# A change to a kernel

A Trainium2 kernel in raw Bass. Each change is traced through the code before it is run; then its result is given, and at the end why.

## The inputs

From the reference program:

~~~python
kernel_name = 'mk_conv_seq_d1_conv_nhwc128_78db3b'
~~~

The reference program's inputs, by name, type and shape:

~~~text
x: float32 [32, 56, 56, 128]
L0_conv_g1: float32 [128]
L0_conv_b1: float32 [128]
L0_conv_w_qkv: float32 [128, 384]
L0_conv_b_qkv: float32 [384]
L0_conv_w_proj: float32 [128, 128]
L0_conv_b_proj: float32 [128]
L0_conv_rel_table: float32 [169, 4]
L0_conv_g2: float32 [128]
L0_conv_b2: float32 [128]
L0_conv_w_fc1: float32 [128, 512]
L0_conv_b_fc1: float32 [512]
L0_conv_w_fc2: float32 [512, 128]
L0_conv_b_fc2: float32 [128]
~~~

## The kernel

This version passes the check below. Parts that the changes do not touch are left out, as marked.

~~~python
from contextlib import ExitStack
import numpy as np
import concourse.bass as bass
from concourse import mybir
F32 = mybir.dt.float32
ALU = mybir.AluOpType
ACT = mybir.ActivationFunctionType
AX_X = mybir.AxisListType.X
ROWS = COLS = 56
C = 128
HEADS = 4
HD = C // HEADS
WIN = 7
SHIFT = 3
N = WIN * WIN
HIDDEN = 4 * C
CHUNKS = HIDDEN // C
WINDOWS = COLS // WIN
PAIRS = WINDOWS // 2
HALF = 64
BANDS = 2
BAND = WINDOWS * N
STEP_ROWS = BANDS * WIN
STEPS = ROWS // STEP_ROWS
TOK = BANDS * COLS
TILES = WIN
STEP = TILES * TOK
IMG = ROWS * COLS
WHOLE = WINDOWS - 1
HEAD = WIN - SHIFT
FIRST = 4
HALVES = ((0, FIRST), (FIRST, TILES))
LOADS = [2, 2, 2, 3]
SCALE = float(HD) ** -0.5
EPS = 1e-5
PER_QKVO = 8
O_USE = (0, 1)
Q_USE, K_USE, V_USE = (2, 5), (3, 6), (4, 7)
BEFORE_STEP_0 = 6
class At:
    def __init__(self, img, s, attn=True, nxt=True, mlp=True):
        self.img, self.s = img, s
        self.attn, self.nxt, self.mlp = attn, nxt, mlp
    def count(self, per, k, d=0):
        return self.img * (STEPS * per) + ((self.s + d) * per + k)
    def slot(self, d=0):
        return (self.s + d) % STEPS
    def image(self, d=0):
        return self.img + (self.s + d) // STEPS
def wait(eng, sem, value):
    if isinstance(value, int) and value <= 0:
        return
    eng.wait_ge(sem, value)
def run_steps(eng, images, step):
    step(At(-1, STEPS - 1, attn=False, mlp=False))
    for s in range(STEPS):
        step(At(0, s, mlp=s > 0))
    if images > 2:
        with eng.Fori(1, images - 1) as img:
            for s in range(STEPS):
                step(At(img, s))
    for s in range(STEPS):
        step(At(images - 1, s, nxt=s < STEPS - 1))
    step(At(images, 0, attn=False, nxt=False))
def swin_block(nc, x, g1, b1, w_qkv, b_qkv, w_proj, b_proj, rel_flipped, g2, b2, w_fc1, b_fc1, w_fc2,
               b_fc2, mask, out):
    images = x.shape[0]
    with ExitStack() as ctx:
        def sb(name, shape, dt=F32):
            return ctx.enter_context(nc.sbuf_tensor(name, shape, dt))
        def sem(name):
            return ctx.enter_context(nc.semaphore(name))
        x_in = sb("x_in", [TOK, STEPS, TILES, C])
        stream = sb("stream", [TOK, STEPS, TILES, C])
        xn1 = sb("xn1", [TOK, TILES, C])
# ... lines 76 to 82 left out
        ve1 = sb("ve1", [TOK, TILES])
        ve2 = sb("ve2", [TOK, TILES])
        rstd1 = sb("rstd1", [TOK, TILES])
# ... lines 86 to 91 left out
        hT = sb("hT", [C, CHUNKS, STEP])
# ... lines 93 to 115 left out
        bias_h = sb("bias_h", [C, CHUNKS])
# ... lines 117 to 122 left out
        minus_half = sb("minus_half", [TOK, TILES])
        ident = sb("ident", [128, 128])
        psum = ctx.enter_context(nc.psum_tensor("psum", [128, 8, 512], F32))
        S_BANK, QKVO_BANK, TOK_BANK = 0, 4, 6
# ... lines 127 to 136 left out
        kd_filled = [sem(f"kd_filled{i}") for i in range(BANDS)]
# ... lines 138 to 142 left out
        var1_ready = sem("var1_ready")
        xn1_ready = sem("xn1_ready")
        scores_biased = sem("scores_biased")
        max_done = sem("max_done")
        scores_shifted = sem("scores_shifted")
        sum_done = sem("sum_done")
        inv_ready = sem("inv_ready")
        residual_added = sem("residual_added")
# ... lines 151 to 155 left out
        out_added = sem("out_added")
        x_biased = sem("x_biased")
        rstd1_ready = sem("rstd1_ready")
        probs_normed = sem("probs_normed")
        rstd2_ready = sem("rstd2_ready")
        x1_biased = sem("x1_biased")
        xT_made = sem("xT_made")
        qkvo_made = sem("qkvo_made")
        scores_made = sem("scores_made")
        probsT_made = sem("probsT_made")
        proj_made = sem("proj_made")
        x2T_made = sem("x2T_made")
        fc1_made = sem("fc1_made")
        fc2_made = sem("fc2_made")
        xT_copied = sem("xT_copied")
        qkvo_copied = sem("qkvo_copied")
        exp_done = sem("exp_done")
        probsT_copied = sem("probsT_copied")
        x2T_copied = sem("x2T_copied")
        gelu_done = sem("gelu_done")
        def qkvo_psum(use):
            return psum[:, QKVO_BANK + use % 2, :]
        def scores_psum(band):
            b = psum[:, S_BANK + 2 * band:S_BANK + 2 * band + 2, 0:2 * HEADS * N]
            return b.rearrange("p b (a n) -> p b a n", a=2)
        def tok_psum(use):
            return psum[:, TOK_BANK + use % 2, :]
        def qkvo_count(at, use, d=0):
            return at.count(PER_QKVO, BEFORE_STEP_0 + use + 1, d)
        X2T, FC1, FC2A, XT, FC2B, PROJ = 0, 2, 10, 11, 13, 14
        def token_pieces(s, dram, img, tile):
            pieces = []
            for band in range(BANDS):
                row = STEP_ROWS * s + WIN * band + SHIFT
                whole = min(WIN, ROWS - row)
                for first, t0, t1 in ((row, 0, whole), (0, whole, WIN)):
                    if t0 < t1:
                        rows = dram[img, first * COLS:(first + t1 - t0) * COLS, :]
                        pieces.append((rows.rearrange("(t p) c -> p t c", p=COLS),
                                       tile[COLS * band:COLS * (band + 1), t0:t1, :]))
            assert len(pieces) == LOADS[s]
            return pieces
        def dma_count(s, img):
            return img * (16 * LOADS[s]) + 16 * LOADS[s]
        def load_rel(eng, half):
            eng.wait_ge(rel_cleared, 1)
            for ni in range(WIN):
                for nj in range(WIN):
                    p = HALF * half + WIN * ni + nj
                    i0, j0 = WIN - 1 - ni, WIN - 1 - nj
                    eng.dma_start(rel[p:p + 1, :, :].rearrange("p h (i j) -> p h i j", i=WIN),
                                  rel_flipped[:, :, i0:i0 + WIN, j0:j0 + WIN]).then_inc(rel_loaded, 16)
        block = ctx.enter_context(nc.Block())
        @block.sync
        def _(sp):
            def load(img, s):
                for src, dst in token_pieces(s, x, img, x_in[:, s, :, :]):
                    sp.dma_start(dst, src).then_inc(x_loaded[s], 16)
            def store(img, s):
                for dst, src in token_pieces(s, out, img, stream[:, s, :, :]):
                    sp.dma_start(dst, src).then_inc(out_stored[s], 16)
            load(0, 0)
            for dst, src in ((wqkv[:, :], w_qkv), (vecs[:, 0:1], g1), (vecs[:, 1:2], b1), (vecs[:, 2:3], g2),
                             (vecs[:, 3:4], b2), (bqkv[:, :], b_qkv), (wproj[:, :], w_proj),
                             (wfc1_raw[:, :], w_fc1), (bfc1[:, :], b_fc1),
                             (wfc2[:, :, :], w_fc2.rearrange("(k p) n -> p k n", p=C)),
                             (brow_proj_in[:, :], b_proj.to_broadcast([TOK, C])),
                             (brow_fc2[:, :], b_fc2.to_broadcast([TOK, C])),
                             (mask_sb[:, :, :, :], mask)):
                sp.dma_start(dst, src).then_inc(weights_loaded, 16)
            load_rel(sp, 0)
            for s in range(1, STEPS):
                load(0, s)
            def fill_kd(at, band):
                wait(sp, qkvo_copied, qkvo_count(at, K_USE[band]))
                wait(sp, scores_made, at.count(2, band + 1))
                for h in range(HEADS):
                    rows = slice(HD * h, HD * (h + 1))
                    sp.dma_start(kd[rows, band, h, :], kT[rows, band, :]).then_inc(kd_filled[band], 16)
            def step(at):
                if at.attn and not (isinstance(at.img, int) and at.img == images - 1):
                    wait(sp, xn1_ready, at.count(2, 2))
                    wait(sp, x_biased, at.count(1, 1))
                    load(at.image(STEPS), at.slot())
                if at.mlp:
                    wait(sp, out_added, at.count(2, 2, -1))
                    store(at.image(-1), at.slot(-1))
                if at.nxt:
                    fill_kd(at, 0)
                    fill_kd(at, 1)
            run_steps(sp, images, step)
            for s in range(STEPS):
                sp.wait_ge(out_stored[s], dma_count(s, images - 1))
        @block.gpsimd
        def _(pool):
            pool.memset(ident[:, :], 0.0).then_inc(ident_zeroed, 1)
            pool.wait_ge(ident_zeroed, 1)
            pool.affine_select(out=ident[:, :], in_=ident[:, :], compare_op=ALU.not_equal, fill=1.0, base=0,
                               pattern=[[-1, 128]], channel_multiplier=1).then_inc(ident_ready, 1)
            pool.memset(minus_half[:, :], -0.5).then_inc(consts_ready, 1)
            pool.wait_ge(consts_ready, 2)
            pool.wait_ge(weights_loaded, 13 * 16)
            def step(at):
                if at.nxt:
                    wait(pool, x_loaded[at.slot(1)], dma_count(at.slot(1), at.image(1)))
                    before = at.image(1) - 1
                    wait(pool, out_stored[at.slot(1)],
                         0 if isinstance(before, int) and before < 0 else dma_count(at.slot(1), before))
                    pool.tensor_tensor(stream[:, at.slot(1), :, :], x_in[:, at.slot(1), :, :],
                                       brow_proj[:, :].unsqueeze(1).to_broadcast([TOK, TILES, C]),
                                       ALU.add).then_inc(x_biased, 1)
                    wait(pool, var1_ready, at.count(1, 1, 1))
                    pool.tensor_tensor(rstd1[:, :], ve1[:, :], minus_half[:, :], ALU.pow).then_inc(rstd1_ready, 1)
                if at.attn:
                    for band in range(BANDS):
                        wait(pool, inv_ready, at.count(2, band + 1))
                        p = probs[:, band, :, :, 0:N].rearrange("p a h m -> p (a h) m")
                        r = row_inv[:, band, :, :].rearrange("p a h -> p (a h)")
                        pool.tensor_tensor(p, p, r.unsqueeze(2).to_broadcast([128, PAIRS * HEADS, N]),
                                           ALU.mult).then_inc(probs_normed, 1)
                    wait(pool, var2_ready, at.count(1, 1))
                    pool.tensor_tensor(rstd2[:, :], ve2[:, :], minus_half[:, :], ALU.pow).then_inc(rstd2_ready, 1)
                    wait(pool, xn2_ready, at.count(2, 2))
                    pool.tensor_tensor(stream[:, at.slot(), :, :], stream[:, at.slot(), :, :],
                                       brow_fc2[:, :].unsqueeze(1).to_broadcast([TOK, TILES, C]),
                                       ALU.add).then_inc(x1_biased, 1)
            run_steps(pool, images, step)
        @block.scalar
        def _(act):
            load_rel(act, 1)
            act.wait_ge(weights_ready, 1)
            act.wait_ge(consts_ready, 2)
            def columns_shifted(image, windows, copy):
                last = windows[:, WHOLE, :, :]
                copy(image[:, :, SHIFT:SHIFT + WHOLE * WIN].rearrange("c i (w j) -> c w i j", j=WIN),
                     windows[:, 0:WHOLE, :, :])
                copy(image[:, :, COLS - HEAD:COLS], last[:, :, 0:HEAD])
                return copy(image[:, :, 0:SHIFT], last[:, :, HEAD:WIN])
            def exp(at, band, d=0):
                wait(act, scores_shifted, at.count(2, band + 1, d))
                wait(act, probsT_made, at.count(4, 2 * band + 2, d - 1))
                act.activation(probs[:, band, :, :, 0:N].rearrange("p a h m -> p (a h) m"),
                               scores[:, band, :, :, :].rearrange("p a h m -> p (a h) m"), ACT.Exp).then_inc(exp_done, 1)
            def copy_probsT(at, band):
                for f in range(2):
                    wait(act, probsT_made, at.count(4, 2 * band + f + 1))
                    act.activation(probsT[:, band, 2 * f:2 * f + 2, :, :].rearrange("p a q n -> p (a q n)"),
                                   psum[:, S_BANK + 2 * band + f, :], ACT.Copy).then_inc(probsT_copied, 1)
            def copy_o(at, band):
                use = O_USE[band]
                wait(act, qkvo_made, qkvo_count(at, use))
                windows = qkvo_psum(use)[:, 0:BAND].rearrange("c (w i j) -> c w i j", i=WIN, j=WIN)
                columns_shifted(oT[:, :, band, :], windows,
                                lambda image, win: act.activation(image, win, ACT.Copy)).then_inc(qkvo_copied, 1)
            def copy_x(h):
                t0, t1 = HALVES[h]
                for band in range(BANDS):
                    rows = tok_psum(XT + h)[:, 0:(t1 - t0) * TOK].rearrange("c (t b j) -> c t b j", b=BANDS, j=COLS)
                    windows = xT[:, band, :, :].rearrange("c w (i j) -> c w i j", j=WIN)
                    last = columns_shifted(rows[:, :, band, :], windows[:, :, t0:t1, :],
                                           lambda image, win: act.activation(win, image, ACT.Copy))
                return last
            def copy_qkv(at, band):
                wait(act, kd_filled[band], at.count(16 * HEADS, 16 * HEADS))
                for use, dst, bias in ((Q_USE[band], qT, bias_q), (K_USE[band], kT, bias_k)):
                    wait(act, qkvo_made, qkvo_count(at, use))
                    act.activation(dst[:, band, :], qkvo_psum(use)[:, 0:BAND], ACT.Identity,
                                   bias=bias[:, :]).then_inc(qkvo_copied, 1)
                use = V_USE[band]
                wait(act, qkvo_made, qkvo_count(at, use))
                for hp in range(2):
                    p = slice(HALF * hp, HALF * hp + N)
                    v = qkvo_psum(use)[p, :].rearrange("m (w q d) -> m w q d", w=WINDOWS, q=2)
                    last = act.activation(vd[p, band, :, :, hp, :], v, ACT.Copy)
                last.then_inc(qkvo_copied, 1)
            def step(at):
                if at.mlp:
                    for h, (t0, t1) in enumerate(HALVES):
                        wait(act, x2T_made, at.count(2, h + 1, -1))
                        act.activation(x2T[:, t0 * TOK:t1 * TOK], tok_psum(X2T + h)[:, 0:(t1 - t0) * TOK],
                                       ACT.Copy).then_inc(x2T_copied, 1)
                    for n in range(BANDS * CHUNKS):
                        band, chunk = divmod(n, CHUNKS)
                        wait(act, fc1_made, at.count(BANDS * CHUNKS, n + 1, -1))
                        act.activation(hT[:, chunk, band * BAND:(band + 1) * BAND], tok_psum(FC1 + n)[:, 0:BAND],
                                       ACT.Gelu, bias=bias_h[:, chunk:chunk + 1]).then_inc(gelu_done, 1)
                if at.attn:
                    exp(at, 1)
                    copy_probsT(at, 0)
                    copy_o(at, 0)
                    copy_probsT(at, 1)
                if at.nxt:
                    for h in range(2):
                        wait(act, xT_made, at.count(2, h + 1, 1))
                        copy_x(h).then_inc(xT_copied, 1)
                if at.attn:
                    copy_o(at, 1)
                if at.nxt:
                    copy_qkv(at, 0)
                    copy_qkv(at, 1)
                    exp(at, 0, 1)
            run_steps(act, images, step)
        @block.vector
        def _(dve):
# ... lines 360 to 375 left out
            dve.tensor_tensor(bias_v[:, :], made[:, 2:3], bqkv[:, 2:3], ALU.add)
            dve.tensor_tensor(bias_h[:, :], made[:, 3:3 + CHUNKS], bfc1[:, :], ALU.add).then_inc(bias_v_ready, 1)
            dve.wait_ge(bias_v_ready, 1)
            dve.tensor_copy(bias_v_wide[:, :], bias_v[:, 0:1].to_broadcast([C, TOK])).then_inc(bias_v_ready, 1)
# ... lines 380 to 388 left out
            def raw_stats(src, raw, t0, t1):
                for t in range(t0, t1):
                    last = dve.bn_stats(raw[:, t, :], src[:, t, :])
                return last
            def mean_var(raw, part, mean, ve, raw_done, parts_done, stats_done, ready, n):
                mean0, mean1 = raw[:, :, 1], raw[:, :, 4]
                wait(dve, raw_done, n)
                dve.tensor_tensor(part[:, 0, :], mean0, mean1, ALU.add)
                dve.tensor_tensor(part[:, 1, :], mean0, mean1, ALU.subtract)
                dve.scalar_tensor_tensor(part[:, 2, :], raw[:, :, 2], C * EPS, raw[:, :, 5], ALU.add,
                                         ALU.add).then_inc(parts_done, 1)
                wait(dve, parts_done, n)
                dve.tensor_scalar(mean[:, :], part[:, 0, :], 0.5, None, ALU.mult)
                dve.scalar_tensor_tensor(part[:, 3, :], part[:, 1, :], 0.25, part[:, 1, :], ALU.mult,
                                         ALU.mult).then_inc(stats_done, 1)
                wait(dve, stats_done, n)
                dve.scalar_tensor_tensor(ve[:, :], part[:, 2, :], 1.0 / C, part[:, 3, :], ALU.mult,
                                         ALU.add).then_inc(ready, 1)
            def normalise(dst, src, mean, rstd, ready):
                for t0, t1 in HALVES:
                    for t in range(t0, t1):
                        last = dve.tensor_scalar(dst[:, t, :], src[:, t, :], mean[:, t:t + 1], rstd[:, t:t + 1],
                                                 ALU.subtract, ALU.mult)
                    last.then_inc(ready, 1)
            def shift_scores(at, band, d=0):
                sc = scores[:, band, :, :, :].rearrange("p (b a) h m -> p b (a h m)", b=2)
                rows = scores[:, band, :, :, :].rearrange("p a h m -> p (a h) m")
                mx = row_max[:, band, :, :].rearrange("p a h -> p (a h)")
                last_band = int(at.s == STEPS - 1 and band == BANDS - 1)
                wait(dve, scores_made, at.count(2, band + 1, d))
                wait(dve, exp_done, at.count(2, band + 1, d - 1))
                dve.tensor_tensor(sc, scores_psum(band).rearrange("p b a n -> p b (a n)"),
                                  bias_rel[:, last_band, :, :, :].rearrange("p (b a) h m -> p b (a h m)", b=2),
                                  ALU.add).then_inc(scores_biased, 1)
                wait(dve, scores_biased, at.count(2, band + 1, d))
                dve.tensor_reduce(mx, rows, AX_X, ALU.max).then_inc(max_done, 1)
                wait(dve, max_done, at.count(2, band + 1, d))
                dve.tensor_tensor(rows, rows, mx.unsqueeze(2).to_broadcast([128, HEADS * PAIRS, N]),
                                  ALU.subtract).then_inc(scores_shifted, 1)
            def inverse_sums(at, band):
                p = probs[:, band, :, :, 0:N].rearrange("p a h m -> p (a h) m")
                s = row_sum[:, band, :, :].rearrange("p a h -> p (a h)")
                r = row_inv[:, band, :, :].rearrange("p a h -> p (a h)")
                wait(dve, exp_done, at.count(2, band + 1))
                dve.tensor_reduce(s, p, AX_X, ALU.add).then_inc(sum_done, 1)
                wait(dve, sum_done, at.count(2, band + 1))
                dve.reciprocal(r, s).then_inc(inv_ready, 1)
            def add_to_stream(slot, use, h):
                t0, t1 = HALVES[h]
                s = stream[:, slot, t0:t1, :].rearrange("p t c -> p (t c)")
                return dve.tensor_tensor(s, tok_psum(use)[0:TOK, 0:(t1 - t0) * C], s, ALU.add)
            def step(at):
                if at.attn:
                    inverse_sums(at, 0)
                if at.nxt:
                    wait(dve, x_loaded[at.slot(1)], dma_count(at.slot(1), at.image(1)))
                    wait(dve, xn1_ready, at.count(2, 2))
                    raw_stats(x_in[:, at.slot(1), :, :], raw1, 0, TILES).then_inc(raw1_done, 1)
                    mean_var(raw1, part1, mean1, ve1, raw1_done, parts1_done, stats1_done, var1_ready,
                             at.count(1, 1, 1))
                if at.attn:
                    shift_scores(at, 1)
                if at.nxt:
                    wait(dve, rstd1_ready, at.count(1, 1, 1))
                    wait(dve, xT_made, at.count(2, 2))
                    normalise(xn1, x_in[:, at.slot(1), :, :], mean1, rstd1, xn1_ready)
                if at.mlp:
                    wait(dve, x1_biased, at.count(1, 1, -1))
                    wait(dve, fc2_made, at.count(2, 1, -1))
                    add_to_stream(at.slot(-1), FC2A, 0).then_inc(out_added, 1)
                if at.attn:
                    inverse_sums(at, 1)
                if at.mlp:
                    wait(dve, fc2_made, at.count(2, 2, -1))
                    add_to_stream(at.slot(-1), FC2B, 1).then_inc(out_added, 1)
                if at.attn:
                    wait(dve, x_biased, at.count(1, 1))
                    for h in range(2):
                        wait(dve, proj_made, at.count(2, h + 1))
                        add_to_stream(at.slot(), PROJ + h, h).then_inc(residual_added, 1)
                    for h, (t0, t1) in enumerate(HALVES):
                        wait(dve, residual_added, at.count(2, h + 1))
                        last = raw_stats(stream[:, at.slot(), :, :], raw2, t0, t1)
                    last.then_inc(raw2_done, 1)
                    mean_var(raw2, part2, mean2, ve2, raw2_done, parts2_done, stats2_done, var2_ready, at.count(1, 1))
                    wait(dve, rstd2_ready, at.count(1, 1))
                    wait(dve, x2T_made, at.count(2, 2, -1))
                    normalise(xn2, stream[:, at.slot(), :, :], mean2, rstd2, xn2_ready)
                if at.nxt:
                    shift_scores(at, 0, 1)
            run_steps(dve, images, step)
        @block.tensor
        def _(pe):
# ... lines 482 to 490 left out
            pe.matmul(psum[0:TOK, QKVO_BANK + 1, 0:C], bias_v_wide[:, :], wproj[:, :], start=True,
                      stop=True).then_inc(brow_product, 1)
            pe.wait_ge(weights_ready, 2)
            pe.wait_ge(ident_ready, 1)
            pe.wait_ge(consts_ready, 2)
            def score_pair(band, pair):
                for w in range(2):
                    cols = slice((2 * pair + w) * N, (2 * pair + w + 1) * N)
                    last = pe.matmul(scores_psum(band)[HALF * w:HALF * w + N, pair // 2, pair % 2, :],
                                     qT[:, band, cols], kd[:, band, :, cols], start=True, stop=True)
                if pair == PAIRS - 1:
                    last.then_inc(scores_made, 1)
            def transpose_tiles(src, use, h):
                t0, t1 = HALVES[h]
                for t in range(t0, t1):
                    last = pe.transpose(tok_psum(use)[:, (t - t0) * TOK:(t - t0 + 1) * TOK], src[:, t, :],
                                        ident[0:TOK, 0:TOK])
                return last
            def transpose_probs(at, band):
                wait(pe, probs_normed, at.count(2, band + 1))
                for f in range(2):
                    for n in range(4):
                        pair, hq = 2 * f + n // 2, n % 2
                        last = pe.transpose(psum[:, S_BANK + 2 * band + f, 128 * n:128 * (n + 1)],
                                            probs[:, band, pair, 2 * hq:2 * hq + 2, :].rearrange("p h m -> p (h m)"),
                                            ident[:, :])
                    last.then_inc(probsT_made, 1)
            def attend(at, band):
                wait(pe, probsT_copied, at.count(4, 2 * band + 2))
                wait(pe, qkvo_copied, qkvo_count(at, V_USE[band], -1))
                for w in range(WINDOWS):
                    for hq in range(2):
                        last = pe.matmul(qkvo_psum(O_USE[band])[HALF * hq:HALF * (hq + 1), w * N:(w + 1) * N],
                                         vd[:, band, w, hq, :, :].rearrange("m p d -> m (p d)"),
                                         probsT[:, band, w // 2, hq, HALF * (w % 2):HALF * (w % 2) + N],
                                         start=True, stop=True)
                last.then_inc(qkvo_made, 1)
            def make_qk(at, band):
                wait(pe, xT_copied, at.count(2, 2, 1))
                for use, w in ((Q_USE[band], wq), (K_USE[band], wk)):
                    wait(pe, qkvo_copied, qkvo_count(at, use - 2))
                    pe.matmul(qkvo_psum(use)[:, 0:BAND], w[:, :], xT[:, band, :, :].rearrange("c w n -> c (w n)"),
                              start=True, stop=True).then_inc(qkvo_made, 1)
            def value_pair(band, pair):
                use = V_USE[band]
                for w in (2 * pair, 2 * pair + 1):
                    for hp in range(2):
                        last = pe.matmul(qkvo_psum(use)[HALF * hp:HALF * hp + N, w * HALF:(w + 1) * HALF],
                                         xT[:, band, w, :], wv[:, hp, :, :].rearrange("c q d -> c (q d)"),
                                         start=True, stop=True)
                if pair == PAIRS - 1:
                    last.then_inc(qkvo_made, 1)
            def project(at, h):
                t0, t1 = HALVES[h]
                for t in range(t0, t1):
                    last = pe.matmul(tok_psum(PROJ + h)[0:TOK, (t - t0) * C:(t - t0 + 1) * C],
                                     oT[:, t, :, :].rearrange("c b j -> c (b j)"), wproj[:, :], start=True, stop=True)
                last.then_inc(proj_made, 1)
            def make_hidden(at, n):
                band, chunk = divmod(n, CHUNKS)
                if n < 2:
                    wait(pe, x2T_copied, at.count(2, n + 1, -1))
                else:
                    wait(pe, gelu_done, at.count(BANDS * CHUNKS, n - 1, -1))
                pe.matmul(tok_psum(FC1 + n)[:, 0:BAND], wfc1[:, chunk * C:(chunk + 1) * C],
                          x2T[:, band * BAND:(band + 1) * BAND], start=True, stop=True).then_inc(fc1_made, 1)
            def make_out(at, use, h):
                t0, t1 = HALVES[h]
                for t in range(t0, t1):
                    for chunk in range(CHUNKS):
                        last = pe.matmul(tok_psum(use)[0:TOK, (t - t0) * C:(t - t0 + 1) * C],
                                         hT[:, chunk, t * TOK:(t + 1) * TOK], wfc2[:, chunk, :],
                                         start=chunk == 0, stop=chunk == CHUNKS - 1)
                last.then_inc(fc2_made, 1)
            def step(at):
                if at.mlp:
                    for h in range(2):
                        wait(pe, xn2_ready, at.count(2, h + 1, -1))
                        wait(pe, residual_added, at.count(2, h + 1, -1))
                        transpose_tiles(xn2, X2T + h, h).then_inc(x2T_made, 1)
                if at.attn:
                    wait(pe, kd_filled[1], at.count(16 * HEADS, 16 * HEADS))
                    wait(pe, probsT_copied, at.count(4, 4, -1))
                for n in range(CHUNKS):
                    if at.attn:
                        score_pair(1, n)
                    if at.mlp:
                        make_hidden(at, n)
                if at.mlp:
                    for n in range(CHUNKS, BANDS * CHUNKS):
                        make_hidden(at, n)
                if at.attn:
                    transpose_probs(at, 0)
                if at.mlp:
                    wait(pe, gelu_done, at.count(BANDS * CHUNKS, BANDS * CHUNKS, -1))
                    make_out(at, FC2A, 0)
                if at.attn:
                    attend(at, 0)
                    transpose_probs(at, 1)
                if at.nxt:
                    wait(pe, xn1_ready, at.count(2, 1, 1))
                    transpose_tiles(xn1, XT, 0).then_inc(xT_made, 1)
                    wait(pe, xn1_ready, at.count(2, 2, 1))
                    wait(pe, out_added, at.count(2, 1, -1))
                    transpose_tiles(xn1, XT + 1, 1).then_inc(xT_made, 1)
                if at.mlp:
                    if at.nxt:
                        wait(pe, xT_copied, at.count(2, 1, 1))
                    make_out(at, FC2B, 1)
                if at.attn:
                    attend(at, 1)
                if at.nxt:
                    make_qk(at, 0)
                if at.attn:
                    wait(pe, qkvo_copied, qkvo_count(at, O_USE[1]))
                    if at.nxt:
                        wait(pe, xT_copied, at.count(2, 2, 1))
                    wait(pe, out_added, at.count(2, 1, -1))
                    project(at, 0)
                    wait(pe, out_added, at.count(2, 2, -1))
                    project(at, 1)
                if at.nxt:
                    wait(pe, qkvo_copied, qkvo_count(at, V_USE[0] - 2))
                    for pair in range(PAIRS):
                        value_pair(0, pair)
                    make_qk(at, 1)
                    wait(pe, qkvo_copied, qkvo_count(at, V_USE[1] - 2))
                    wait(pe, kd_filled[0], at.count(16 * HEADS, 16 * HEADS, 1))
                    wait(pe, probsT_copied, at.count(4, 2))
                    for pair in range(PAIRS):
                        value_pair(1, pair)
                        score_pair(0, pair)
            run_steps(pe, images, step)
def window_mask():
    part = np.zeros((2, WIN), np.int64)
    part[1, WIN - SHIFT:] = 1
    full = np.zeros((128, 2, PAIRS, N), np.float32)
    for last_band in range(2):
        for w in range(WINDOWS):
            region = (2 * part[last_band][:, None] + part[int(w == WINDOWS - 1)][None, :]).reshape(-1)
            differ = region[:, None] != region[None, :]
            p0 = HALF * (w % 2)
            full[p0:p0 + N, last_band, w // 2, :] = np.where(differ, -100.0, 0.0)
    return full
def kernel(x, L0_conv_g1, L0_conv_b1, L0_conv_w_qkv, L0_conv_b_qkv, L0_conv_w_proj, L0_conv_b_proj,
# ... lines 636 to 662 left out
    for name, a in laid.items():
        arrays[f"in_{name}"] = np.ascontiguousarray(a)
        aps.append(nc.dram_tensor(f"in_{name}", a.shape, F32, kind="ExternalInput").ap())
    aps.append(nc.dram_tensor("out", (shape[0], IMG, C), F32, kind="ExternalOutput").ap())
# ... lines 667 to 670 left out
~~~

## The check

Each version is built for the chip and then run in the instruction-level simulator with its race detector on. The run must end, and the outputs must be finite and agree with the reference within bounds. A version can fail by a data race, a semaphore race, a deadlock, NaN or inf, wrong values, a read of memory that it has not written, or a refusal by the build. The simulator fills memory that was never written with NaN and refuses most reads of bytes that still belong to an earlier tile.

## Change 1, to the kernel above

~~~diff
--- before.py
+++ after.py
@@ -35,12 +35,12 @@
 EPS = 1e-5
 PER_QKVO = 8
 O_USE = (0, 1)
-Q_USE, K_USE, V_USE = (2, 5), (3, 6), (4, 7)
+Q_USE, K_USE, V_USE = (2, 4), (3, 5), (6, 7)
 BEFORE_STEP_0 = 6
 class At:
-    def __init__(self, img, s, attn=True, nxt=True, mlp=True):
+    def __init__(self, img, s, attn=True, nxt=True, hidden=True, mlp_out=True):
         self.img, self.s = img, s
-        self.attn, self.nxt, self.mlp = attn, nxt, mlp
+        self.attn, self.nxt, self.hidden, self.mlp_out = attn, nxt, hidden, mlp_out
     def count(self, per, k, d=0):
         return self.img * (STEPS * per) + ((self.s + d) * per + k)
     def slot(self, d=0):
@@ -52,9 +52,9 @@
         return
     eng.wait_ge(sem, value)
 def run_steps(eng, images, step):
-    step(At(-1, STEPS - 1, attn=False, mlp=False))
+    step(At(-1, STEPS - 1, attn=False, hidden=False, mlp_out=False))
     for s in range(STEPS):
-        step(At(0, s, mlp=s > 0))
+        step(At(0, s, hidden=s > 0, mlp_out=s > 1))
     if images > 2:
         with eng.Fori(1, images - 1) as img:
             for s in range(STEPS):
@@ -62,6 +62,7 @@
     for s in range(STEPS):
         step(At(images - 1, s, nxt=s < STEPS - 1))
     step(At(images, 0, attn=False, nxt=False))
+    step(At(images, 1, attn=False, nxt=False, hidden=False))
 def swin_block(nc, x, g1, b1, w_qkv, b_qkv, w_proj, b_proj, rel_flipped, g2, b2, w_fc1, b_fc1, w_fc2,
                b_fc2, mask, out):
     images = x.shape[0]
@@ -182,7 +183,7 @@
             return psum[:, TOK_BANK + use % 2, :]
         def qkvo_count(at, use, d=0):
             return at.count(PER_QKVO, BEFORE_STEP_0 + use + 1, d)
-        X2T, FC1, FC2A, XT, FC2B, PROJ = 0, 2, 10, 11, 13, 14
+        FC2, X2T, FC1, XT, PROJ = 0, 2, 4, 12, 14
         def token_pieces(s, dram, img, tile):
             pieces = []
             for band in range(BANDS):
@@ -237,9 +238,9 @@
                     wait(sp, xn1_ready, at.count(2, 2))
                     wait(sp, x_biased, at.count(1, 1))
                     load(at.image(STEPS), at.slot())
-                if at.mlp:
-                    wait(sp, out_added, at.count(2, 2, -1))
-                    store(at.image(-1), at.slot(-1))
+                if at.mlp_out:
+                    wait(sp, out_added, at.count(2, 2, -2))
+                    store(at.image(-2), at.slot(-2))
                 if at.nxt:
                     fill_kd(at, 0)
                     fill_kd(at, 1)
@@ -264,8 +265,6 @@
                     pool.tensor_tensor(stream[:, at.slot(1), :, :], x_in[:, at.slot(1), :, :],
                                        brow_proj[:, :].unsqueeze(1).to_broadcast([TOK, TILES, C]),
                                        ALU.add).then_inc(x_biased, 1)
-                    wait(pool, var1_ready, at.count(1, 1, 1))
-                    pool.tensor_tensor(rstd1[:, :], ve1[:, :], minus_half[:, :], ALU.pow).then_inc(rstd1_ready, 1)
                 if at.attn:
                     for band in range(BANDS):
                         wait(pool, inv_ready, at.count(2, band + 1))
@@ -273,6 +272,10 @@
                         r = row_inv[:, band, :, :].rearrange("p a h -> p (a h)")
                         pool.tensor_tensor(p, p, r.unsqueeze(2).to_broadcast([128, PAIRS * HEADS, N]),
                                            ALU.mult).then_inc(probs_normed, 1)
+                if at.nxt:
+                    wait(pool, var1_ready, at.count(1, 1, 1))
+                    pool.tensor_tensor(rstd1[:, :], ve1[:, :], minus_half[:, :], ALU.pow).then_inc(rstd1_ready, 1)
+                if at.attn:
                     wait(pool, var2_ready, at.count(1, 1))
                     pool.tensor_tensor(rstd2[:, :], ve2[:, :], minus_half[:, :], ALU.pow).then_inc(rstd2_ready, 1)
                     wait(pool, xn2_ready, at.count(2, 2))
@@ -291,9 +294,9 @@
                      windows[:, 0:WHOLE, :, :])
                 copy(image[:, :, COLS - HEAD:COLS], last[:, :, 0:HEAD])
                 return copy(image[:, :, 0:SHIFT], last[:, :, HEAD:WIN])
-            def exp(at, band, d=0):
-                wait(act, scores_shifted, at.count(2, band + 1, d))
-                wait(act, probsT_made, at.count(4, 2 * band + 2, d - 1))
+            def exp(at, band):
+                wait(act, scores_shifted, at.count(2, band + 1))
+                wait(act, probsT_made, at.count(4, 2 * band + 2, -1))
                 act.activation(probs[:, band, :, :, 0:N].rearrange("p a h m -> p (a h) m"),
                                scores[:, band, :, :, :].rearrange("p a h m -> p (a h) m"), ACT.Exp).then_inc(exp_done, 1)
             def copy_probsT(at, band):
@@ -315,12 +318,13 @@
                     last = columns_shifted(rows[:, :, band, :], windows[:, :, t0:t1, :],
                                            lambda image, win: act.activation(win, image, ACT.Copy))
                 return last
-            def copy_qkv(at, band):
+            def copy_qk(at, band):
                 wait(act, kd_filled[band], at.count(16 * HEADS, 16 * HEADS))
                 for use, dst, bias in ((Q_USE[band], qT, bias_q), (K_USE[band], kT, bias_k)):
                     wait(act, qkvo_made, qkvo_count(at, use))
                     act.activation(dst[:, band, :], qkvo_psum(use)[:, 0:BAND], ACT.Identity,
                                    bias=bias[:, :]).then_inc(qkvo_copied, 1)
+            def copy_v(at, band):
                 use = V_USE[band]
                 wait(act, qkvo_made, qkvo_count(at, use))
                 for hp in range(2):
@@ -328,22 +332,31 @@
                     v = qkvo_psum(use)[p, :].rearrange("m (w q d) -> m w q d", w=WINDOWS, q=2)
                     last = act.activation(vd[p, band, :, :, hp, :], v, ACT.Copy)
                 last.then_inc(qkvo_copied, 1)
+            def gelu(at, n):
+                band, chunk = divmod(n, CHUNKS)
+                wait(act, fc1_made, at.count(BANDS * CHUNKS, n + 1, -1))
+                act.activation(hT[:, chunk, band * BAND:(band + 1) * BAND], tok_psum(FC1 + n)[:, 0:BAND],
+                               ACT.Gelu, bias=bias_h[:, chunk:chunk + 1]).then_inc(gelu_done, 1)
             def step(at):
-                if at.mlp:
+                if at.attn:
+                    exp(at, 0)
+                    exp(at, 1)
+                if at.hidden:
                     for h, (t0, t1) in enumerate(HALVES):
                         wait(act, x2T_made, at.count(2, h + 1, -1))
                         act.activation(x2T[:, t0 * TOK:t1 * TOK], tok_psum(X2T + h)[:, 0:(t1 - t0) * TOK],
                                        ACT.Copy).then_inc(x2T_copied, 1)
-                    for n in range(BANDS * CHUNKS):
-                        band, chunk = divmod(n, CHUNKS)
-                        wait(act, fc1_made, at.count(BANDS * CHUNKS, n + 1, -1))
-                        act.activation(hT[:, chunk, band * BAND:(band + 1) * BAND], tok_psum(FC1 + n)[:, 0:BAND],
-                                       ACT.Gelu, bias=bias_h[:, chunk:chunk + 1]).then_inc(gelu_done, 1)
-                if at.attn:
-                    exp(at, 1)
-                    copy_probsT(at, 0)
-                    copy_o(at, 0)
-                    copy_probsT(at, 1)
+                for band in range(BANDS):
+                    if at.hidden:
+                        gelu(at, 4 * band)
+                        gelu(at, 4 * band + 1)
+                    if at.attn:
+                        copy_probsT(at, band)
+                    if at.hidden:
+                        gelu(at, 4 * band + 2)
+                        gelu(at, 4 * band + 3)
+                    if at.attn and band == 0:
+                        copy_o(at, 0)
                 if at.nxt:
                     for h in range(2):
                         wait(act, xT_made, at.count(2, h + 1, 1))
@@ -351,9 +364,10 @@
                 if at.attn:
                     copy_o(at, 1)
                 if at.nxt:
-                    copy_qkv(at, 0)
-                    copy_qkv(at, 1)
-                    exp(at, 0, 1)
+                    copy_qk(at, 0)
+                    copy_qk(at, 1)
+                    copy_v(at, 0)
+                    copy_v(at, 1)
             run_steps(act, images, step)
         @block.vector
         def _(dve):
@@ -410,19 +424,19 @@
                         last = dve.tensor_scalar(dst[:, t, :], src[:, t, :], mean[:, t:t + 1], rstd[:, t:t + 1],
                                                  ALU.subtract, ALU.mult)
                     last.then_inc(ready, 1)
-            def shift_scores(at, band, d=0):
+            def shift_scores(at, band):
                 sc = scores[:, band, :, :, :].rearrange("p (b a) h m -> p b (a h m)", b=2)
                 rows = scores[:, band, :, :, :].rearrange("p a h m -> p (a h) m")
                 mx = row_max[:, band, :, :].rearrange("p a h -> p (a h)")
                 last_band = int(at.s == STEPS - 1 and band == BANDS - 1)
-                wait(dve, scores_made, at.count(2, band + 1, d))
-                wait(dve, exp_done, at.count(2, band + 1, d - 1))
+                wait(dve, scores_made, at.count(2, band + 1))
+                wait(dve, exp_done, at.count(2, band + 1, -1))
                 dve.tensor_tensor(sc, scores_psum(band).rearrange("p b a n -> p b (a n)"),
                                   bias_rel[:, last_band, :, :, :].rearrange("p (b a) h m -> p b (a h m)", b=2),
                                   ALU.add).then_inc(scores_biased, 1)
-                wait(dve, scores_biased, at.count(2, band + 1, d))
+                wait(dve, scores_biased, at.count(2, band + 1))
                 dve.tensor_reduce(mx, rows, AX_X, ALU.max).then_inc(max_done, 1)
-                wait(dve, max_done, at.count(2, band + 1, d))
+                wait(dve, max_done, at.count(2, band + 1))
                 dve.tensor_tensor(rows, rows, mx.unsqueeze(2).to_broadcast([128, HEADS * PAIRS, N]),
                                   ALU.subtract).then_inc(scores_shifted, 1)
             def inverse_sums(at, band):
@@ -439,28 +453,24 @@
                 return dve.tensor_tensor(s, tok_psum(use)[0:TOK, 0:(t1 - t0) * C], s, ALU.add)
             def step(at):
                 if at.attn:
+                    shift_scores(at, 0)
+                    shift_scores(at, 1)
                     inverse_sums(at, 0)
+                    inverse_sums(at, 1)
+                if at.mlp_out:
+                    wait(dve, x1_biased, at.count(1, 1, -2))
+                    for h in range(2):
+                        wait(dve, fc2_made, at.count(2, h + 1, -2))
+                        add_to_stream(at.slot(-2), FC2 + h, h).then_inc(out_added, 1)
                 if at.nxt:
                     wait(dve, x_loaded[at.slot(1)], dma_count(at.slot(1), at.image(1)))
                     wait(dve, xn1_ready, at.count(2, 2))
                     raw_stats(x_in[:, at.slot(1), :, :], raw1, 0, TILES).then_inc(raw1_done, 1)
                     mean_var(raw1, part1, mean1, ve1, raw1_done, parts1_done, stats1_done, var1_ready,
                              at.count(1, 1, 1))
-                if at.attn:
-                    shift_scores(at, 1)
-                if at.nxt:
                     wait(dve, rstd1_ready, at.count(1, 1, 1))
                     wait(dve, xT_made, at.count(2, 2))
                     normalise(xn1, x_in[:, at.slot(1), :, :], mean1, rstd1, xn1_ready)
-                if at.mlp:
-                    wait(dve, x1_biased, at.count(1, 1, -1))
-                    wait(dve, fc2_made, at.count(2, 1, -1))
-                    add_to_stream(at.slot(-1), FC2A, 0).then_inc(out_added, 1)
-                if at.attn:
-                    inverse_sums(at, 1)
-                if at.mlp:
-                    wait(dve, fc2_made, at.count(2, 2, -1))
-                    add_to_stream(at.slot(-1), FC2B, 1).then_inc(out_added, 1)
                 if at.attn:
                     wait(dve, x_biased, at.count(1, 1))
                     for h in range(2):
@@ -474,8 +484,6 @@
                     wait(dve, rstd2_ready, at.count(1, 1))
                     wait(dve, x2T_made, at.count(2, 2, -1))
                     normalise(xn2, stream[:, at.slot(), :, :], mean2, rstd2, xn2_ready)
-                if at.nxt:
-                    shift_scores(at, 0, 1)
             run_steps(dve, images, step)
         @block.tensor
         def _(pe):
@@ -493,13 +501,13 @@
             pe.wait_ge(weights_ready, 2)
             pe.wait_ge(ident_ready, 1)
             pe.wait_ge(consts_ready, 2)
-            def score_pair(band, pair):
-                for w in range(2):
-                    cols = slice((2 * pair + w) * N, (2 * pair + w + 1) * N)
-                    last = pe.matmul(scores_psum(band)[HALF * w:HALF * w + N, pair // 2, pair % 2, :],
+            def make_scores(band):
+                for w in range(WINDOWS):
+                    half, pair = HALF * (w % 2), w // 2
+                    cols = slice(w * N, (w + 1) * N)
+                    last = pe.matmul(scores_psum(band)[half:half + N, pair // 2, pair % 2, :],
                                      qT[:, band, cols], kd[:, band, :, cols], start=True, stop=True)
-                if pair == PAIRS - 1:
-                    last.then_inc(scores_made, 1)
+                last.then_inc(scores_made, 1)
             def transpose_tiles(src, use, h):
                 t0, t1 = HALVES[h]
                 for t in range(t0, t1):
@@ -531,15 +539,14 @@
                     wait(pe, qkvo_copied, qkvo_count(at, use - 2))
                     pe.matmul(qkvo_psum(use)[:, 0:BAND], w[:, :], xT[:, band, :, :].rearrange("c w n -> c (w n)"),
                               start=True, stop=True).then_inc(qkvo_made, 1)
-            def value_pair(band, pair):
+            def make_values(band):
                 use = V_USE[band]
-                for w in (2 * pair, 2 * pair + 1):
+                for w in range(WINDOWS):
                     for hp in range(2):
                         last = pe.matmul(qkvo_psum(use)[HALF * hp:HALF * hp + N, w * HALF:(w + 1) * HALF],
                                          xT[:, band, w, :], wv[:, hp, :, :].rearrange("c q d -> c (q d)"),
                                          start=True, stop=True)
-                if pair == PAIRS - 1:
-                    last.then_inc(qkvo_made, 1)
+                last.then_inc(qkvo_made, 1)
             def project(at, h):
                 t0, t1 = HALVES[h]
                 for t in range(t0, t1):
@@ -554,72 +561,63 @@
                     wait(pe, gelu_done, at.count(BANDS * CHUNKS, n - 1, -1))
                 pe.matmul(tok_psum(FC1 + n)[:, 0:BAND], wfc1[:, chunk * C:(chunk + 1) * C],
                           x2T[:, band * BAND:(band + 1) * BAND], start=True, stop=True).then_inc(fc1_made, 1)
-            def make_out(at, use, h):
+            def make_out(at, h):
+                wait(pe, residual_added, at.count(2, h + 1, -1))
                 t0, t1 = HALVES[h]
                 for t in range(t0, t1):
                     for chunk in range(CHUNKS):
-                        last = pe.matmul(tok_psum(use)[0:TOK, (t - t0) * C:(t - t0 + 1) * C],
+                        last = pe.matmul(tok_psum(FC2 + h)[0:TOK, (t - t0) * C:(t - t0 + 1) * C],
                                          hT[:, chunk, t * TOK:(t + 1) * TOK], wfc2[:, chunk, :],
                                          start=chunk == 0, stop=chunk == CHUNKS - 1)
                 last.then_inc(fc2_made, 1)
             def step(at):
-                if at.mlp:
+                if at.attn:
+                    for band in range(BANDS):
+                        wait(pe, kd_filled[band], at.count(16 * HEADS, 16 * HEADS))
+                        wait(pe, probsT_copied, at.count(4, 2 * band + 2, -1))
+                        make_scores(band)
+                if at.mlp_out:
+                    wait(pe, gelu_done, at.count(BANDS * CHUNKS, BANDS * CHUNKS, -2))
+                    make_out(at, 0)
+                    make_out(at, 1)
+                if at.hidden:
                     for h in range(2):
                         wait(pe, xn2_ready, at.count(2, h + 1, -1))
-                        wait(pe, residual_added, at.count(2, h + 1, -1))
+                        wait(pe, out_added, at.count(2, h + 1, -2))
                         transpose_tiles(xn2, X2T + h, h).then_inc(x2T_made, 1)
-                if at.attn:
-                    wait(pe, kd_filled[1], at.count(16 * HEADS, 16 * HEADS))
-                    wait(pe, probsT_copied, at.count(4, 4, -1))
-                for n in range(CHUNKS):
+                for band in range(BANDS):
+                    if at.hidden:
+                        make_hidden(at, 4 * band)
+                        make_hidden(at, 4 * band + 1)
                     if at.attn:
-                        score_pair(1, n)
-                    if at.mlp:
-                        make_hidden(at, n)
-                if at.mlp:
-                    for n in range(CHUNKS, BANDS * CHUNKS):
-                        make_hidden(at, n)
-                if at.attn:
-                    transpose_probs(at, 0)
-                if at.mlp:
-                    wait(pe, gelu_done, at.count(BANDS * CHUNKS, BANDS * CHUNKS, -1))
-                    make_out(at, FC2A, 0)
-                if at.attn:
-                    attend(at, 0)
-                    transpose_probs(at, 1)
-                if at.nxt:
-                    wait(pe, xn1_ready, at.count(2, 1, 1))
-                    transpose_tiles(xn1, XT, 0).then_inc(xT_made, 1)
-                    wait(pe, xn1_ready, at.count(2, 2, 1))
-                    wait(pe, out_added, at.count(2, 1, -1))
-                    transpose_tiles(xn1, XT + 1, 1).then_inc(xT_made, 1)
-                if at.mlp:
-                    if at.nxt:
-                        wait(pe, xT_copied, at.count(2, 1, 1))
-                    make_out(at, FC2B, 1)
+                        transpose_probs(at, band)
+                    if at.hidden:
+                        make_hidden(at, 4 * band + 2)
+                        make_hidden(at, 4 * band + 3)
+                    if at.attn and band == 0:
+                        attend(at, 0)
+                if at.nxt:
+                    for h in range(2):
+                        wait(pe, xn1_ready, at.count(2, h + 1, 1))
+                        wait(pe, gelu_done, at.count(BANDS * CHUNKS, BANDS * CHUNKS - 1 + h, -1))
+                        transpose_tiles(xn1, XT + h, h).then_inc(xT_made, 1)
                 if at.attn:
                     attend(at, 1)
                 if at.nxt:
                     make_qk(at, 0)
+                    make_qk(at, 1)
                 if at.attn:
                     wait(pe, qkvo_copied, qkvo_count(at, O_USE[1]))
-                    if at.nxt:
-                        wait(pe, xT_copied, at.count(2, 2, 1))
-                    wait(pe, out_added, at.count(2, 1, -1))
-                    project(at, 0)
-                    wait(pe, out_added, at.count(2, 2, -1))
-                    project(at, 1)
-                if at.nxt:
-                    wait(pe, qkvo_copied, qkvo_count(at, V_USE[0] - 2))
-                    for pair in range(PAIRS):
-                        value_pair(0, pair)
-                    make_qk(at, 1)
-                    wait(pe, qkvo_copied, qkvo_count(at, V_USE[1] - 2))
-                    wait(pe, kd_filled[0], at.count(16 * HEADS, 16 * HEADS, 1))
-                    wait(pe, probsT_copied, at.count(4, 2))
-                    for pair in range(PAIRS):
-                        value_pair(1, pair)
-                        score_pair(0, pair)
+                    for h in range(2):
+                        if at.nxt:
+                            wait(pe, xT_copied, at.count(2, h + 1, 1))
+                        else:
+                            wait(pe, gelu_done, at.count(BANDS * CHUNKS, BANDS * CHUNKS - 1 + h, -1))
+                        project(at, h)
+                if at.nxt:
+                    for band in range(BANDS):
+                        wait(pe, qkvo_copied, qkvo_count(at, V_USE[band] - 2))
+                        make_values(band)
             run_steps(pe, images, step)
 def window_mask():
     part = np.zeros((2, WIN), np.int64)
~~~

### Trace

1. The diff, in order.
- `Q_USE, K_USE, V_USE` become (2,4), (3,5), (6,7): QKVO banks 4 and 5, `qkvo_made`, `qkvo_copied`.
- `At` splits `mlp` into `hidden` and `mlp_out`. `run_steps` changes the guards and adds `At(images, 1, attn=False, nxt=False, hidden=False)`.
- Token bank uses become FC2=0, X2T=2, FC1=4, XT=12, PROJ=14, on banks 6 and 7.
- SP stores step s-2, guarded by `out_added`.
- Pool computes `rstd1` after the two probability products.
- ACT: both `exp` calls come first, gelus interleave with `copy_probsT`, and `copy_qkv` splits into `copy_qk` and `copy_v`.
- DVE: both `shift_scores` first, both `inverse_sums`, then the s-2 output adds, then `xn1`, then the residual and `xn2`.
- PE: `make_scores` for both bands, `make_out` of s-2, X2T, hidden work interleaved with probability transposes and `attend(at, 0)`, XT, `attend(at, 1)`, q and k, project, values. `make_out` gains a wait on `residual_added`.

2. QKVO numbering. PE issues O0, O1, Q0, K0, Q1, K1, V0, V1, which are uses 0 to 7, and ACT copies in that order. In `At(-1, 3)`, use 2 counts -32 + 24 + 6 + 3 = 1, the first increment; V1 counts 6. In `At(0, 0)`, O0 counts 7. Is bank parity kept? Q1 (use 4, bank 4) waits for use 2 copied; V0 (6) waits for use 4; V1 (7) for use 5; `attend` waits for V of its band at d=-1, on the same parity. Each bank is freed by its previous user's copy, and `vd` is complete as well.

3. kd, kT and qT. `make_scores` waits `kd_filled[band]` at `at.count(64, 64)`: 64 at step 0, which the fill in `At(-1, 3)` supplies (four DMAs of 16). The next fill waits `scores_made` at `count(2, band + 1)`, so it follows the reads of kd. `copy_qk` waits the full `kd_filled` count before it overwrites kT. For qT, ACT waits `qkvo_made` from a matmul that follows the score matmuls; the Trainium skill (TensorE page) says matmuls start and complete in program order, so the score reads are finished.

4. S banks 0 to 3. Scores of step s overwrite the transposed probabilities of s-1: the wait is `probsT_copied` at `count(4, 2 * band + 2, -1)`, which is the last copy of that band. The transposes later overwrite scores, behind `probs_normed`, which follows `inv_ready`, `exp_done`, `scores_shifted`, and hence the DVE read of the scores. Both directions are held.

5. Banks 6 and 7, for a middle step. FC2+h follows PROJ+h of s-1, with `residual_added` at d=-1. X2T+h follows FC2+h, with `out_added` at d=-2. FC1 0 and 1 follow `x2T_copied`; FC1 n follows gelu n-2. XT+0 waits gelu count 8-1+0 = 7, the gelu of n=6, whose use is 10, bank 6. XT+1 waits 8, bank 7. PROJ+h waits `xT_copied`, or the gelu when nothing is next. At step 0 the gelu wait is -1 and skipped; its prior bank user is XT of the prologue, copied before `make_qk` of the prologue. At step 1 X2T follows PROJ through `xn2_ready`, issued after DVE waited for `residual_added`. No bank overlap appears.

6. hT is one buffer. In step s `make_out` reads the values of s-2, then gelu writes those of s-1. Can gelu 0 overtake the reads? It waits `fc1_made` from a matmul issued after `make_out`, and PE completes in order. Conversely `make_out` waits `gelu_done` 8 at d=-2, all of the earlier gelus. Held.

7. Circular waits in the steady state. PE offers both score groups first; DVE shifts 0 and 1; ACT runs exp 0 and 1; DVE sums; Pool normalises. PE then does hidden 0 and 1, whose ACT gelus precede `copy_probsT(at, 0)`. `make_hidden` 2 needs gelu 0, `make_hidden` 4 needs gelu 2, and ACT runs gelu 2 and 3 before `copy_o(at, 0)`, while `attend(at, 0)` sits after `make_hidden` 3 on PE. Pool produces `rstd1` after `probs_normed`, and DVE asks for it after both inverse sums. These close without a cycle.

8. Streams. In step s Pool biases slot s+1, whose previous content is step s-3, stored by SP in step s-1. SP's store waits `out_added` for s-3, added by DVE in step s-1. Pool's `out_stored` wait therefore looks only backwards. The final store, in `At(images, 1)`, has `image(-2)` = images + (-1)//4 = images - 1 and slot 3, which is the right target.

9. The tail, with numbers. Steps with `attn` are the 4·images real ones. Each increments `residual_added` twice, through `add_to_stream(at.slot(), PROJ + h, h).then_inc(residual_added, 1)`, for a total of 8·images. `At(images, 0)` runs `make_out` and waits images·8 + (-1·2 + 1) = 8·images - 1, then 8·images: both met.

10. `At(images, 1)` has `mlp_out` true by default. PE first waits `gelu_done` at d=-2: 32·images - 8 + 8 = 32·images, met by the gelus in `At(images, 0)`. `make_out(at, 0)` then runs `wait(pe, residual_added, at.count(2, h + 1, -1))`. The value is images·8 + ((1-1)·2 + 1) = 8·images + 1. Does anything provide that increment? It would belong to step (images, 0), which has `attn=False`, so DVE skips the residual block. The wait helper skips only values at or below zero, and this one is positive.

11. Could unseen preamble code add to `residual_added`? DVE itself waits `residual_added` at exactly `count(2, h + 1)` right after the increments, so an offset would leave that wait loose in the passing kernel. The passing kernel's largest PE wait was at `At(images, 0)`, 8·images, consistent with no offset.

12. Consequence: PE never issues the last `make_out`. DVE in `At(images, 1)` waits `fc2_made` at 8·images + (1-2)·2 + 1 = 8·images - 1, while only 8·images - 2 have arrived. SP waits `out_added` for its store, then `out_stored[3]` for the last image. All three stand still.

13. Weighing. Banks, qkvo counts, hT and kd are ordered for every step before the tail; no race was found that would come first. The unguarded `residual_added` wait of the added epilogue step asks for 8·images + 1 when 8·images is the total, on every schedule. The forecast is a hang at the end of the run.

Verdict before the run: it deadlocks (chance of passing: 3 in 100).

### Result

The version deadlocked.

~~~text
DeadlockException: Deadlock detected!
simulate(): machine quiescent with 42 timeline(s) still parked — deadlock:
  core 0 I-2896: parked on SemWait { wait: SyncWait { sync_type: semaphore, id: 149, ant_name: Some("fc2_made"), wait_mode: sem_ge_imm, wait_value: Some(255), wait_reg: None }, receive_overhead_ns: 7 }
  core 0 I-469: parked on SemWait { wait: SyncWait { sync_type: semaphore, id: 136, ant_name: Some("out_added"), wait_mode: sem_ge_imm, wait_value: Some(256), wait_reg: None }, receive_overhead_ns: 0 }
  core 0 I-5394: parked on SemWait { wait: SyncWait { sync_type: semaphore, id: 130, ant_name: Some("residual_added"), wait_mode: sem_ge_imm, wait_value: Some(257), wait_reg: None }, receive_overhead_ns: 29 }
[cut]
~~~

## Trying a fix

Steps 10 to 12 found this fault: PE is parked on `residual_added` 257, which is 8·32 + 1 for 32 images. `fc2_made` 255 on DVE and `out_added` 256 on SP follow from it. The message is cut; a repair must drop only the epilogue's wait.

~~~diff
--- before.py
+++ after.py
@@ -563,5 +563,6 @@
                           x2T[:, band * BAND:(band + 1) * BAND], start=True, stop=True).then_inc(fc1_made, 1)
             def make_out(at, h):
-                wait(pe, residual_added, at.count(2, h + 1, -1))
+                if at.hidden:
+                    wait(pe, residual_added, at.count(2, h + 1, -1))
                 t0, t1 = HALVES[h]
                 for t in range(t0, t1):
~~~

Among steps with `mlp_out`, only `At(images, 1)` has `hidden` false, so every possible residual wait stays. There the last users of banks 6 and 7 are the hidden products 6 and 7, whose gelu reads the full `gelu_done` wait covers. The remaining epilogue counts come out at their totals: `fc2_made` 256, `out_added` 256. The risk is a race later in the run that the hang kept from being reported; the printed orderings show none. Chance of passing: 90 in 100.

The patched version passed the check.

The run confirms that the epilogue wait was the fault and that no later hang or race hid behind it; the patched version was not run on a chip. The patch cures the fault: the skipped wait had no projection left to protect. It gives up no overlap and no part of the change. The wait could instead stand in PE's `step`, before each `make_out` call and under `at.hidden`.

## Why change 1 failed

A wait for at least a count can end only if its producer reaches that count under its own guard. DVE increments `residual_added` under `if at.attn:`, while the change put PE's wait into a helper that runs under `mlp_out`, whose last step, `At(images, 1)`, is one past the last step of the old guard. In the passing kernel the wait stood under `if at.mlp:`, whose deepest step is `At(images, 0)`.

A chip would hang too: the Trainium skill's page on debugging hangs lists unsatisfiable semaphore waits as a cause (not run).

The trace in hindsight. The forecast was right. Steps 9 and 10 decided it, the total against the count asked for, and step 12 named the other two parked waits. Step 11 partly guesses about left-out preamble lines; the parked wait settles that nothing unseen supplied the increment. The closings on banks, `hT` and `kd` in steps 2 to 8 are supported by the pass of the patched version, in the simulator only.

To carry over. When a software pipeline gains an extra drain step, evaluate every wait that step still executes, helpers included, at the last step's numbers, and compare it with the total its producer ever reaches under its own guard.
